# A change to a kernel

A Trainium2 kernel in Tile. Each change is traced through the code before it is run; then its result is given, and at the end why.

## The kernel

This version passes the check below. Parts that the changes do not touch are left out, as marked.

~~~python
import math
from contextlib import ExitStack
import numpy as np
import concourse.bass as bass
import concourse.tile as tile
from concourse import mybir
from concourse.masks import make_identity
from concourse._compat import with_exitstack
F32 = mybir.dt.float32
F32R = mybir.dt.float32r
BF16 = mybir.dt.bfloat16
F16 = mybir.dt.float16
I16 = mybir.dt.int16
AF = mybir.ActivationFunctionType
ALU = mybir.AluOpType
AX = mybir.AxisListType
PSUM = bass.MemoryType.PSUM
DRAM = bass.MemoryType.DRAM
B, S, HID = 4, 512, 512
NH, NS, D = 16, 8, 32
DM, DI, NST, DTR = 256, 512, 16, 16
# ... lines 22 to 27 stand in the diff
def _shape_constants():
# ... lines 29 to 38 stand in the diff
    for c in range(4):
# ... lines 40 to 49 stand in the diff
@with_exitstack
def tile_decoder_layer(
    ctx: ExitStack,
    tc: tile.TileContext,
    x: bass.AP,
# ... lines 55 to 75 left out
    wpT: bass.AP,
    cst: bass.AP,
    out: bass.AP,
):
    nc = tc.nc
# ... lines 81 to 87 stand in the diff
    nc.sync.dma_start(cs, cst)
# ... lines 89 to 105 stand in the diff
    nc.vector.memset(poshalf, 0.5)
    a_sb = const.tile([P, 4, NST], F32, name="a_sb")
    cw_sb = const.tile([P, 4, 4], F32, name="cw_sb")
# ... lines 109 to 122 stand in the diff
    nc.scalar.activation(a_sb, a_sb, AF.Exp)
    nc.vector.tensor_scalar(a_sb, a_sb, -1.0, None, ALU.mult)
    da = [const.tile([P, 2, S], F32, name=f"da{i}") for i in range(3)]
    for t in da:
        nc.gpsimd.memset(t[:, :, 0:1], 0.0)
# ... lines 128 to 137 stand in the diff
    def mamba_prep(b):
        ct = mpool.tile([P, 2, S], F32, tag="ct", name=f"ct{b}")
# ... lines 140 to 146 stand in the diff
                )
            ue = u[:, eb, :]
            nc.scalar.activation(
                ue, ps, AF.Identity, bias=cb_sb[:, eb : eb + 1], scale=cw_sb[:, eb, 3:4]
            )
            for t in (2, 1, 0):
                sh = 3 - t
                nc.vector.scalar_tensor_tensor(
                    ue[:, sh:], ps[:, : S - sh], cw_sb[:, eb, t : t + 1], ue[:, sh:], ALU.mult, ALU.add
# ... lines 156 to 167 stand in the diff
        ai = mpool.tile([P, 4, S], F32, tag="dbu", bufs=3, name=f"ai{b}")
# ... lines 169 to 200 stand in the diff
        for hf in range(2):
            dat = da[(2 * (16 * b + n) + hf) % 3]
            for i in range(2):
                eb = 2 * hf + i
                nc.scalar.activation(
                    dat[:, i, 1:], delta[:, eb, 1:], AF.Exp, scale=a_sb[:, eb, n : n + 1]
                )
            hh = h[:, 2 * hf : 2 * hf + 2, :].rearrange("p k l -> p (k l)")
# ... lines 209 to 215 stand in the diff
            yield from mamba_prep(b)
            for n in range(NST):
# ... lines 218 to 237 stand in the diff
        nc.vector.tensor_tensor(m, m, s, ALU.is_gt)
        nc.vector.tensor_tensor(s, s, a, ALU.subtract)
        nc.vector.tensor_tensor(a, a, s, ALU.add)
        nc.vector.tensor_tensor(a, a, m, ALU.mult)
        nc.vector.tensor_scalar(w.bitcast(I16), w.bitcast(I16), -0x8000, None, ALU.bitwise_and)
        nc.vector.tensor_tensor(w.bitcast(I16), w.bitcast(I16), a.bitcast(I16), ALU.bitwise_or)
        nc.sync.dma_start(dst, w3)
    bones = const.tile([P, P], BF16, name="bones")
    nc.vector.memset(bones, 0.0)
    nc.vector.memset(bones[0:64, 0:64], 1.0 / 64)
    nc.vector.memset(bones[64:128, 64:128], 1.0 / 64)
    def quant_stream(qp, psf):
        for f in range(4):
            for k in range(4):
                quant_tile(
                    qp, psf, wguT[k * P : (k + 1) * P, f * 1024 : (f + 1) * 1024], guq[k][f], f"g{k}_{f}"
                )
                yield 1.0
        for f in range(8):
            quant_tile(
                qp, psf, wpT[f * 256 : (f + 1) * 256, :].rearrange("(a p) d -> p a d", p=P), wpq[f], f"p{f}"
            )
            yield 1.0
    class Stream:
        def __init__(self, gen, total):
            self.gen, self.total, self.at, self.live = gen, total, 0.0, True
        def step(self):
            try:
                self.at += next(self.gen)
            except StopIteration:
                self.live = False
                self.at = self.total
        def advance(self, frac):
            while self.live and self.at < frac * self.total:
                self.step()
        def finish(self):
            while self.live:
                self.step()
    mam = Stream(mamba_stream(), 4 * (14 + 16 * 7.0))
    actx = ExitStack()
# ... lines 278 to 294 stand in the diff
        for k in range(4):
            raw = pool.tile([P, HID], F32, tag="raw", bufs=2, name=f"w{nm}raw{k}")
            nc.sync.dma_start(raw, w_[k * P : (k + 1) * P, :])
            nc.scalar.copy(hi[:, k, :], raw)
            nc.vector.tensor_tensor(lo[:, k, :], raw, hi[:, k, :].bitcast(F32), ALU.subtract)
        return hi, lo
    def split_x(pool, b, key):
        xhi = pool.tile([P, 4, S], F32R, tag="xhi", name=f"xhi{key}{b}")
        xlo = pool.tile([P, 4, S], F32R, tag="xlo", name=f"xlo{key}{b}")
        for k in range(4):
            raw = pool.tile([P, S], F32, tag="raw", bufs=2, name=f"xraw{key}{b}_{k}")
            nc.sync.dma_start(raw, xT[k * P : (k + 1) * P, b * S : (b + 1) * S])
            nc.scalar.copy(xhi[:, k, :], raw)
            nc.vector.tensor_tensor(xlo[:, k, :], raw, xhi[:, k, :].bitcast(F32), ALU.subtract)
        return xhi, xlo
    def mm3(ps, whi, wlo, xhi, xlo, first, last):
        nc.tensor.matmul(ps, whi, xhi, start=first, stop=False)
        nc.tensor.matmul(ps, whi, xlo, start=False, stop=False)
        nc.tensor.matmul(ps, wlo, xhi, start=False, stop=last)
    p_at = 0.0
    P_TOTAL = 4 * 38 + 4 * 80 + 4 * 85.0
# ... lines 316 to 335 stand in the diff
        dn = qk.tile([P, D], F32, name="dn")
        nc.sync.dma_start(pn, pos)
        nc.sync.dma_start(dn, dirs)
        sq2 = qk.tile([P, 2], F32, name="sq2")
        t32 = qk.tile([P, D], F32, name="t32")
        for i, v_ in enumerate((pn, dn)):
            nc.vector.tensor_tensor(t32, v_, v_, ALU.mult)
            nc.vector.tensor_reduce(sq2[:, i : i + 1], t32, AX.X, ALU.add)
        nc.gpsimd.tensor_tensor(sq2, sq2, poshalf, ALU.pow)
# ... lines 345 to 352 left out
        nc.vector.tensor_tensor(t32, pn, dn, ALU.mult)
        nc.vector.tensor_reduce(npd, t32, AX.X, ALU.add)
        nc.vector.tensor_scalar(npd, npd, -1.0, None, ALU.mult)
        nc.vector.tensor_scalar(pn, pn, -2.0, None, ALU.mult)
        pmT = qk.tile([P, P], F32, name="pmT")
        dmT = qk.tile([P, P], F32, name="dmT")
        ex = qk.tile([P, 4, D], F32, name="ex")
        for v_, dst in ((pn, pmT), (dn, dmT)):
# ... lines 361 to 367 stand in the diff
        nc.sync.dma_start(nis, lsc)
        nc.scalar.activation(nis, nis, AF.Exp)
        nc.vector.tensor_scalar(nis, nis, 0.3, 1.2, ALU.max, ALU.min)
        nc.vector.tensor_tensor(nis, nis, nis, ALU.mult)
        nc.vector.reciprocal(nis, nis)
        nc.vector.tensor_scalar(nis, nis, -0.5, None, ALU.mult)
        la = qk.tile([NH, NS], F32, name="la")
# ... lines 375 to 382 left out
        lad = dram.tile([P, 1], F32, name="lad")
        nc.sync.dma_start(lad.rearrange("(h n) o -> h (n o)", h=NH), la)
        amp = qk.tile([P, 1], F32, name="amp")
        nc.sync.dma_start(amp, lad)
        sg = qk.tile([P, 2], F32, name="sg")
        nc.sync.dma_start(sg[:, 0:1], bc(dstr, [P, 1]))
        nc.sync.dma_start(sg[:, 1:2], bc(gstr, [P, 1]))
        nc.scalar.activation(sg, sg, AF.Exp, scale=-1.0)
# ... lines 391 to 403 stand in the diff
        nc.vector.tensor_scalar(s1k, dsc, -1.0, 1.0, ALU.mult, ALU.add)
        nc.vector.tensor_tensor(s1q, s1k, amp, ALU.mult)
# ... lines 406 to 413 stand in the diff
            for c in range(4):
                r = slice(32 * c, 32 * c + 32)
                nc.tensor.matmul(tp[r, :], onesbd, sq[:, c, :], start=False, stop=True, skip_group_check=True)
            for c in range(4):
                r = slice(32 * c, 32 * c + 32)
                nc.tensor.matmul(pj[r, :], dmT[:, r], q32[:, c, :], start=True, stop=True, skip_group_check=True)
            d2 = qk.tile([P, S], F32, tag="d2", name=f"d2{nm}{b}")
            pp = qk.tile([P, S], F32, tag="pp", name=f"pp{nm}{b}")
# ... lines 422 to 428 left out
            dst = qan[b] if nm == "q" else qk.tile([P, S], F32, tag="ka", name=f"ka{b}")
            nc.vector.scalar_tensor_tensor(dst, pp, s2, d2, ALU.mult, ALU.add)
            return dst
        def qkv_stream():
            for b in range(B):
                xhi, xlo = split_x(qk, b, "q")
                yield 0.5
                ka = None
                for nm in ("q", "k"):
                    whi, wlo = whl[nm]
# ... lines 439 to 464 stand in the diff
                        ka = affinity(b, "k", q32, sq, s1k, dsc)
# ... lines 466 to 502 stand in the diff
            follow()
    with tc.tile_pool(name="att", bufs=1) as at:
        wo_sb = at.tile([P, 4, HID], F32, name="wo_sb")
        nc.sync.dma_start(wo_sb, wo.rearrange("(k p) h -> p k h", p=P))
        QS = [at.tile([97, 4, S], F32R, name=f"QS{i}") for i in range(2)]
        KS = [at.tile([97, 4, S], F32R, name=f"KS{i}") for i in range(2)]
        one_f = at.tile([97, S], F32, name="one_f")
# ... lines 510 to 514 left out
        dens = {}
        avs = {}
        def load_group(g):
            b, c = divmod(g, 4)
            nc.gpsimd.dma_start(QS[g % 2][0:96], qst[b][c].rearrange("h r f -> r h f"))
            nc.gpsimd.dma_start(KS[g % 2][0:96], kst[b][c].rearrange("h r f -> r h f"))
            vt = at.tile([P, 4, P], F32, tag="vt", bufs=2, name=f"vt{g}")
            nc.sync.dma_start(vt, vd[b][:, :, c * P : (c + 1) * P].rearrange("t p h -> p t h"))
# ... lines 523 to 538 stand in the diff
            nc.gpsimd.dma_start(
                QS[g % 2][96:97].rearrange("o h f -> o (h f)"), mrow
# ... lines 541 to 554 stand in the diff
            if kb == 0:
                avs[g] = ps_a(f"av{g}")
                if c == 0:
                    dens[b] = ps_d(f"den{b}")
            for h in range(4):
                r = slice(32 * h, 32 * h + 32)
                nc.tensor.matmul(
                    avs[g][r, :], vts[g][:, kb, r], pt[:, h, :], start=(kb == 0), stop=(kb == 3), skip_group_check=True
                )
            for h in range(4):
                r = slice(32 * h, 32 * h + 32)
                nc.tensor.matmul(
                    dens[b][r, :], onesel[:, c, :], pt[:, h, :],
                    start=(kb == 0 and c == 0), stop=(kb == 3 and c == 3), skip_group_check=True,
                )
        def att_stream():
            load_group(0)
            mx = at.tile([P, 16], F32, tag="mx", bufs=2, name="mx0")
            for h in range(4):
                score_head(0, h, mx)
            max_row(0, mx)
# ... lines 576 to 585 stand in the diff
                prev = None
                for kb in range(4):
                    pt = unit_scores(g, kb)
                    if prev is not None:
                        unit_values(g, *prev)
                    prev = (kb, pt)
                    if nx and kb < 2:
                        score_head(g + 1, 2 * kb, mx)
                        score_head(g + 1, 2 * kb + 1, mx)
# ... lines 595 to 640 stand in the diff
        quant.finish()
    actx.close()
    fp = ctx.enter_context(tc.tile_pool(name="ffn", bufs=1))
    fps = ctx.enter_context(tc.tile_pool(name="fps", bufs=1, space=PSUM))
    def ps_f(name, shape=(P, 512)):
        return fps.tile(list(shape), F32, tag="f", bufs=3, name=name)
    wgu = fp.tile([P, 4, 2 * FH], BF16, name="wgu")
# ... lines 648 to 688 stand in the diff
                tt = slice(t * P, (t + 1) * P)
# ... lines 690 to 695 stand in the diff
                nc.gpsimd.dma_start(wpt, wpq[j // 2])
            gps, ups = ps_f(f"g{b}_{j}"), ps_f(f"u{b}_{j}")
            for ps, c0 in ((gps, j * P), (ups, FH + j * P)):
                for k in range(4):
                    w_ = wgu[:, k, c0 : c0 + P]
                    nc.tensor.matmul(ps, w_, hi[:, k, :], start=(k == 0), stop=False)
                    nc.tensor.matmul(ps, w_, lo[:, k, :], start=False, stop=(k == 3))
            if pend is not None:
                proj(*pend)
# ... lines 705 to 729 stand in the diff
            nc.vector.scalar_tensor_tensor(y, acc[t], inv[:, t : t + 1], y, ALU.mult, ALU.add)
            layer_norm(fp, y, y, f"3_{b}_{t}")
            nc.sync.dma_start(out[b * S + t * P : b * S + (t + 1) * P, :], y)
        yield 2.0
# ... lines 734 to 756 stand in the diff
    "xT": lambda i: i["x"].reshape(B * S, HID).T,
    "ctxT": lambda i: i["ctx_1024"].transpose(0, 2, 1),
    "wq": lambda i: i["L0_attn_Wq"],
    "wk": lambda i: i["L0_attn_Wk"],
    "wv": lambda i: i["L0_attn_Wv"],
    "wo": lambda i: i["L0_attn_Wo"],
    "pos": lambda i: i["L0_attn_splat_positions"].reshape(P, D),
    "dirs": lambda i: i["L0_attn_splat_directions"].reshape(P, D),
# ... lines 765 to 780 left out
def kernel(**inputs):
# ... lines 782 to 786 left out
    for name, lay in _LAYOUT.items():
        a = np.ascontiguousarray(lay(raw))
        arrays[f"in_{name}_dram"] = a
        args.append(
            nc.dram_tensor(f"in_{name}_dram", a.shape, mybir.dt.from_np(a.dtype), kind="ExternalInput").ap()
        )
    args.append(nc.dram_tensor("out_0_dram", (B * S, HID), F32, kind="ExternalOutput").ap())
# ... lines 794 to 797 left out
~~~

## The check

Each version is built for the chip and then run in the instruction-level simulator with its race detector on. The run must end, and the outputs must be finite and agree with the reference within bounds. A version can fail by a data race, a semaphore race, a deadlock, NaN or inf, wrong values, a read of memory that it has not written, or a refusal by the build. The simulator fills memory that was never written with NaN and refuses most reads of bytes that still belong to an earlier tile. Tile gives a tile its slot at its first write; tiles of one tag take their slots in the order in which the code first writes them, while other ready work may be reordered; a deadlock over slots is found when the kernel is built. The race detector takes semaphore waits and drains, with what follows from them, as order. Queue order serves between TensorE's matmuls and transposes, except in the row-tile case below; on another engine it does not order a compute instruction's write after an earlier compute instruction's read, whatever the distance. It also counts as data races, when nothing orders them, two engines on one PSUM bank and 32-partition quadrant, reads included; two matmuls from different row tiles of one tiling mode into one bank and quadrant; and two Pool instructions in which different Q7 cores both read or both write the same 16 partitions, the cores being counted from each operand's start partition. A wait on an engine's compute instruction covers its earlier compute instructions. Most reads of SBUF or PSUM bytes last written under another tensor's name are refused, padding included.

## Change 1, to the kernel above

~~~diff
--- before.py
+++ after.py
@@ -22,6 +22,7 @@
 FH = 2048
 P = 128
 XS = 2048.0
+HS = 0.5 / (XS * XS)
 LN_EPS = 1e-5
 RMS_EPS = float(np.finfo(np.float32).eps)
 SM = 1.0 / math.sqrt(D)
@@ -29,10 +30,6 @@
     r = np.arange(P)
     rc, rj = r // 32, (r // 8) % 4
     m4 = (rj[:, None] == np.arange(4)[None, :]).astype(np.float32)
-    selc = np.zeros((P, 4, P), np.float32)
-    for c in range(4):
-        for j in range(4):
-            selc[32 * j + c, c, 32 * j : 32 * j + 32] = 1.0
     dmap = np.zeros((P, P), np.float32)
     dmap[r, 32 * rj + rc] = 1.0
     onesel = np.zeros((P, 4, 32), np.float32)
@@ -40,10 +37,9 @@
         onesel[:, c, c] = 1.0
     onesel[:, 0, 4:] = 1.0
     onesbd = (r[:, None] // 32 == np.arange(32)[None, :] // 8).astype(np.float32)
+    quad = (r[:, None] % 32 == 0).astype(np.float32)
     return np.ascontiguousarray(
-        np.concatenate(
-            [m4, selc.reshape(P, -1), dmap, dmap.T, onesel.reshape(P, -1), onesbd], axis=1
-        )
+        np.concatenate([m4, dmap, onesel.reshape(P, -1), onesbd, quad], axis=1)
     )
 def bc(ap, shape):
     return ap.to_broadcast(shape)
@@ -81,7 +77,7 @@
     const = ctx.enter_context(tc.tile_pool(name="const", bufs=1))
     dram = ctx.enter_context(tc.tile_pool(name="dram", bufs=1, space=DRAM))
     mpool = ctx.enter_context(tc.tile_pool(name="mam", bufs=1))
-    mps = ctx.enter_context(tc.tile_pool(name="mps", bufs=1, space=PSUM))
+    psum = {}
     ident = const.tile([P, P], F32, name="ident")
     make_identity(nc, ident)
     cs = const.tile([P, cst.shape[1]], F32, name="cs")
@@ -89,17 +85,15 @@
     o = 0
     m4 = cs[:, o : o + 4]
     o += 4
-    selc0 = cs[:, o : o + 512]
-    o += 512
     dmap = cs[:, o : o + P]
-    o += P
-    sel20 = cs[:, o : o + P]
     o += P
     onesel = cs[:, o : o + P].rearrange("p (c m) -> p c m", c=4)
     o += P
     onesbd = cs[:, o : o + 32]
-    ones1 = const.tile([P, 1], F32, name="ones1")
-    nc.vector.memset(ones1, 1.0)
+    o += 32
+    quad = cs[:, o : o + 1]
+    ones32 = const.tile([P, 32], F32, name="ones32")
+    nc.vector.memset(ones32, 1.0)
     neghalf = const.tile([P, 4], F32, name="neghalf")
     nc.vector.memset(neghalf, -0.5)
     poshalf = const.tile([P, 2], F32, name="poshalf")
@@ -109,14 +103,24 @@
     cb_sb = const.tile([P, 4], F32, name="cb_sb")
     dtb_sb = const.tile([P, 4], F32, name="dtb_sb")
     dsk_sb = const.tile([P, 4], F32, name="dsk_sb")
-    xp_sb = const.tile([P, 4, 48], F32, name="xp_sb")
-    dt_sb = const.tile([DTR, DI], F32, name="dt_sb")
+    xp_sb = const.tile([P, 4, P], F32, name="xp_sb")
+    dt_sb = const.tile([80, DI], F32R, name="dt_sb")
     inp_sb = const.tile([P, 2, DI], F32, name="inp_sb")
     nc.sync.dma_start(inp_sb, inpT.rearrange("(k p) e -> p k e", p=P))
     nc.sync.dma_start(cw_sb, cw.rearrange("(k p) t -> p k t", p=P))
     nc.sync.dma_start(cb_sb, cb.rearrange("(k p) o -> p (k o)", p=P))
-    nc.sync.dma_start(xp_sb, xpT.rearrange("(k p) m -> p k m", p=P))
-    nc.sync.dma_start(dt_sb, dtT)
+    nc.gpsimd.memset(xp_sb, 0.0)
+    xpv = xpT.rearrange("(k p) m -> p k m", p=P)
+    for r_ in range(3):
+        nc.sync.dma_start(xp_sb[:, :, 32 * r_ : 32 * r_ + DTR], xpv[:, :, :DTR])
+    nc.sync.dma_start(xp_sb[:, :, 96:], xpv[:, :, DTR:])
+    with tc.tile_pool(name="dtset", bufs=1) as dtp:
+        dtr = dtp.tile([80, DI], F32, name="dtr")
+        nc.gpsimd.memset(dtr, 0.0)
+        for r_ in range(3):
+            nc.sync.dma_start(dtr[32 * r_ : 32 * r_ + DTR, :], dtT)
+        nc.scalar.copy(dt_sb, dtr)
+        nc.vector.tensor_tensor(dt_sb[64:80, :], dtr[64:80, :], dt_sb[64:80, :].bitcast(F32), ALU.subtract)
     nc.sync.dma_start(dtb_sb, dtb.rearrange("(k p) o -> p (k o)", p=P))
     nc.sync.dma_start(dsk_sb, dskip.rearrange("(k p) o -> p (k o)", p=P))
     nc.sync.dma_start(a_sb, alog.rearrange("(k p) n -> p k n", p=P))
@@ -128,10 +132,16 @@
     qst = [[dram.tile([4, 96, S], F32, name=f"qst{b}_{c}") for c in range(4)] for b in range(B)]
     kst = [[dram.tile([4, 96, S], F32, name=f"kst{b}_{c}") for c in range(4)] for b in range(B)]
     vd = [dram.tile([4, P, HID], F32, name=f"vd{b}") for b in range(B)]
-    xdd = [dram.tile([48, S], F32, name=f"xdd{b}") for b in range(B)]
+    xdd = [dram.tile([32, S], F32, name=f"xdd{b}") for b in range(B)]
     accd = [dram.tile([4, P, S], F32, name=f"accd{b}") for b in range(B)]
     x1d = [dram.tile([4, P, HID], F32, name=f"x1d{b}") for b in range(B)]
     x2d = [dram.tile([4, P, HID], F32, name=f"x2d{b}") for b in range(B)]
+    x2hd = [dram.tile([P, 4, S], F16, name=f"x2hd{b}") for b in range(B)]
+    x2ld = [dram.tile([P, 4, S], F16, name=f"x2ld{b}") for b in range(B)]
+    d1d = [dram.tile([P, S], F32, name=f"d1d{b}") for b in range(B)]
+    d2d = [dram.tile([P, S], F32, name=f"d2d{b}") for b in range(B)]
+    r1d = [dram.tile([4, 4, S], F32, name=f"r1d{b}") for b in range(B)]
+    r2d = [dram.tile([4, 4, S], F32, name=f"r2d{b}") for b in range(B)]
     guq = [[dram.tile([P, 1024], BF16, name=f"guq{k}_{f}") for f in range(4)] for k in range(4)]
     wpq = [dram.tile([P, 2, 512], BF16, name=f"wpq{f}") for f in range(8)]
     mst = {}
@@ -140,7 +150,7 @@
         nc.sync.dma_start(ct, ctxT[b].rearrange("(k p) l -> p k l", p=P))
         u = mpool.tile([P, 4, S], F32, tag="u", name=f"u{b}")
         for eb in range(4):
-            ps = mps.tile([P, S], F32, tag="m", name=f"xin{b}_{eb}")
+            ps = psum["m"](f"xin{b}_{eb}")
             for k in range(2):
                 nc.tensor.matmul(
                     ps, inp_sb[:, k, eb * P : (eb + 1) * P], ct[:, k, :], start=(k == 0), stop=(k == 1)
@@ -156,12 +166,15 @@
                 )
             yield 2.0
         nc.scalar.activation(u, u, AF.Silu)
-        xps = mps.tile([48, S], F32, tag="m", name=f"xps{b}")
+        xps = psum["m"](f"xps{b}")
         for eb in range(4):
             nc.tensor.matmul(xps, xp_sb[:, eb, :], u[:, eb, :], start=(eb == 0), stop=(eb == 3))
-        xd = mpool.tile([48, S], F32, tag="xd", name=f"xd{b}")
-        nc.scalar.copy(xd, xps)
-        nc.sync.dma_start(xdd[b], xd)
+        xd = mpool.tile([80, S], F32R, tag="xd", name=f"xd{b}")
+        nc.scalar.copy(xd, xps[0:80, :])
+        nc.vector.tensor_tensor(xd[32:48, :], xps[32:48, :], xd[32:48, :].bitcast(F32), ALU.subtract)
+        xbc = mpool.tile([P, S], F32, tag="e", bufs=2, name=f"xbc{b}")
+        nc.scalar.copy(xbc[96:, :], xps[96:, :])
+        nc.sync.dma_start(xdd[b], xbc[96:, :])
         yield 2.0
         delta = mpool.tile([P, 4, S], F32, tag="delta", name=f"delta{b}")
         du = mpool.tile([P, 4, S], F32, tag="du", name=f"du{b}")
@@ -169,32 +182,29 @@
         for eb in range(4):
             nc.scalar.activation(ai[:, eb, :], u[:, eb, :], AF.Copy, scale=dsk_sb[:, eb : eb + 1])
         nc.sync.dma_start(accd[b].rearrange("k p l -> p k l"), ai)
-        es, ms = [], []
         for eb in range(4):
-            ps = mps.tile([P, S], F32, tag="m", name=f"dps{b}_{eb}")
-            nc.tensor.matmul(ps, dt_sb[:, eb * P : (eb + 1) * P], xd[0:DTR, :], start=True, stop=True)
+            ps = psum["m"](f"dps{b}_{eb}")
+            nc.tensor.matmul(ps, dt_sb[:, eb * P : (eb + 1) * P], xd, start=True, stop=True)
             e = mpool.tile([P, S], F32, tag="e", bufs=2, name=f"e{b}_{eb}")
-            m = mpool.tile([P, S], F32, tag="mx", bufs=2, name=f"m{b}_{eb}")
             db = dtb_sb[:, eb : eb + 1]
+            m, w = du[:, eb, :], delta[:, eb, :]
             nc.scalar.activation(e, ps, AF.Abs, bias=db)
             nc.vector.tensor_scalar(m, ps, db, 0.0, ALU.add, ALU.max)
             nc.scalar.activation(e, e, AF.Exp, scale=-1.0)
-            de = delta[:, eb, :]
-            nc.vector.tensor_scalar(de, e, 1.0, None, ALU.add)
-            nc.vector.scalar_tensor_tensor(e, de, 1.0, e, ALU.subtract, ALU.subtract)
+            nc.vector.tensor_scalar(w, e, 1.0, None, ALU.add)
+            nc.vector.scalar_tensor_tensor(e, w, 1.0, e, ALU.subtract, ALU.subtract)
             nc.gpsimd.tensor_tensor(m, m, e, ALU.subtract)
-            es.append(e)
-            ms.append(m)
-            nc.scalar.activation(de, de, AF.Ln)
-            nc.gpsimd.tensor_tensor(de, de, m, ALU.add)
-            nc.vector.tensor_tensor(du[:, eb, :], de, u[:, eb, :], ALU.mult)
             yield 2.0
+        nc.scalar.activation(delta, delta, AF.Ln)
+        nc.gpsimd.tensor_tensor(delta, delta, du, ALU.add)
+        nc.vector.tensor_tensor(du, delta, u, ALU.mult)
+        yield 2.0
         mst[b] = (delta, du)
     def mamba_step(b, n):
         delta, du = mst[b]
         bct = mpool.tile([P, 2, S], F32, tag="bc", bufs=2, name=f"bc{b}_{n}")
         nc.sync.dma_start(
-            bct, bc(xdd[b][DTR + n : 48 : NST, :].unsqueeze(0), [P, 2, S])
+            bct, bc(xdd[b][n:32:NST, :].unsqueeze(0), [P, 2, S])
         )
         h = mpool.tile([P, 4, S], F32, tag="dbu", bufs=3, name=f"h{b}_{n}")
         nc.gpsimd.tensor_tensor(h, du, bc(bct[:, 0:1, :], [P, 4, S]), ALU.mult)
@@ -209,7 +219,8 @@
             nc.vector.tensor_tensor_scan(
                 hh, dat.rearrange("p k l -> p (k l)"), hh, 0.0, ALU.mult, ALU.add
             )
-        nc.vector.tensor_tensor(h, h, bc(bct[:, 1:2, :], [P, 4, S]), ALU.mult)
+            hc = h[:, 2 * hf : 2 * hf + 2, :]
+            nc.vector.tensor_tensor(hc, hc, bc(bct[:, 1:2, :], [P, 2, S]), ALU.mult)
         nc.gpsimd.dma_start(accd[b].rearrange("k p l -> p k l"), h, accum_op=ALU.add)
     def mamba_stream():
         for b in range(B):
@@ -218,20 +229,60 @@
                 mamba_step(b, n)
                 yield 7.0
             mdone.add(b)
-    mdone = set()
+    mdone, xdone, gdone = set(), set(), set()
+    def layer_norm(pool, dst, src, key):
+        st = pool.tile([P, 6], F32, tag="lnst", bufs=2, name=f"lnst{key}")
+        mv = pool.tile([P, 2], F32, tag="lnmv", bufs=2, name=f"lnmv{key}")
+        rs = pool.tile([P, 1], F32, tag="lnrs", bufs=2, name=f"lnrs{key}")
+        nc.vector.bn_stats(st, src)
+        nc.vector.bn_aggr(mv, st)
+        nc.vector.tensor_scalar(rs, mv[:, 1:2], LN_EPS, None, ALU.add)
+        nc.gpsimd.tensor_tensor(rs, rs, neghalf[:, 0:1], ALU.pow)
+        nc.vector.tensor_scalar(dst, src, mv[:, 0:1], rs, ALU.subtract, ALU.mult)
+    def gate(b):
+        yg = mpool.tile([P, 4, S], F32, tag="dbu", bufs=3, name=f"yg{b}")
+        nc.sync.dma_start(yg, accd[b].rearrange("k p l -> p k l"))
+        z = mpool.tile([P, 4, S], F32, tag="u", name=f"z{b}")
+        nc.sync.dma_start(z, x1d[b].rearrange("k p l -> p k l"))
+        nc.scalar.activation(z, z, AF.Silu)
+        nc.gpsimd.tensor_tensor(yg, yg, z, ALU.mult)
+        for lb in range(4):
+            ll = slice(lb * P, (lb + 1) * P)
+            ps = psum["m"](f"yT{b}_{lb}")
+            for eb in range(4):
+                nc.tensor.transpose(ps[:, eb * P : (eb + 1) * P], yg[:, eb, ll], ident)
+            x2 = mpool.tile([P, HID], F32, tag="e", bufs=2, name=f"x2_{b}_{lb}")
+            nc.sync.dma_start(x2, x1d[b][lb])
+            nc.vector.tensor_tensor(x2, x2, ps, ALU.add)
+            layer_norm(mpool, x2, x2, f"2_{b}_{lb}")
+            nc.sync.dma_start(x2d[b][lb], x2)
+            pt = psum["m"](f"x2T{b}_{lb}")
+            for k in range(4):
+                nc.tensor.transpose(pt[:, k * P : (k + 1) * P], x2[:, k * P : (k + 1) * P], ident)
+            pv = pt.rearrange("p (k l) -> p k l", k=4)
+            hi = mpool.tile([P, 4, P], F16, tag="x2hi", name=f"x2hi{b}_{lb}")
+            lo = mpool.tile([P, 4, P], F16, tag="x2lo", name=f"x2lo{b}_{lb}")
+            nc.scalar.activation(hi, pv, AF.Copy, scale=XS)
+            nc.vector.scalar_tensor_tensor(lo, pv, XS, hi, ALU.mult, ALU.subtract)
+            nc.sync.dma_start(x2hd[b][:, :, ll], hi)
+            nc.sync.dma_start(x2ld[b][:, :, ll], lo)
+        gdone.add(b)
+    def gate_ready():
+        for b in range(B):
+            if b in mdone and b in xdone and b not in gdone:
+                gate(b)
     def quant_tile(qp, psf, src, dst, key):
         w = qp.tile([P, 1024], BF16, tag="qw", bufs=1, name=f"qw{key}")
         w3 = w if len(src.shape) == 2 else w.rearrange("p (a b) -> p a b", a=src.shape[1])
         nc.gpsimd.dma_start(w3, src)
         a = qp.tile([P, 1024], BF16, tag="qa", name=f"qa{key}")
-        nc.vector.tensor_scalar(a.bitcast(I16), w.bitcast(I16), 0x7FFF, None, ALU.bitwise_and)
-        ps = psf(f"qps{key}")
+        nc.scalar.activation(a, w, AF.Abs)
+        s = qp.tile([P, 1024], BF16, tag="qs", name=f"qs{key}")
         for i in range(2):
-            nc.tensor.matmul(
-                ps[:, i, :], bones, a[:, i * 512 : (i + 1) * 512], start=True, stop=True
-            )
-        s = qp.tile([P, 1024], BF16, tag="qs", name=f"qs{key}")
-        nc.scalar.copy(s.rearrange("p (a b) -> p a b", a=2), ps)
+            ps = psf(f"qps{key}_{i}")
+            cc = slice(i * 512, (i + 1) * 512)
+            nc.tensor.matmul(ps, bones, a[:, cc], start=True, stop=True)
+            nc.scalar.copy(s[:, cc], ps)
         nc.vector.tensor_scalar(s, s, 1e-8, None, ALU.max)
         m = qp.tile([P, 1024], BF16, tag="qm", name=f"qm{key}")
         nc.vector.tensor_scalar(m, a, 2.0, None, ALU.mult)
@@ -278,17 +329,17 @@
     apool = actx.enter_context(tc.tile_pool(name="attk", bufs=1))
     qan = [apool.tile([P, S], F32, name=f"qan{b}") for b in range(B)]
     kvm = [apool.tile([P, P], F32, name=f"kvm{b}") for b in range(B)]
-    selc = apool.tile([P, 4, P], F32, name="selc")
-    sel2 = apool.tile([P, P], F32, name="sel2")
+    blend = apool.tile([P, 2], F32, name="blend")
     qpool = actx.enter_context(tc.tile_pool(name="qnt", bufs=1))
     aps = actx.enter_context(tc.tile_pool(name="aps", bufs=1, space=PSUM))
-    def ps_s(name):
-        return aps.tile([P, 2, 512], F32, tag="s", bufs=2, name=name)
-    def ps_a(name, shape=(P, 512)):
-        return aps.tile(list(shape), F32, tag="av", bufs=2, name=name)
-    def ps_d(name, shape=(P, 512)):
-        return aps.tile(list(shape), F32, tag="den", bufs=1, name=name)
-    quant = Stream(quant_stream(qpool, ps_s), 24.0)
+    def ps_b(name, shape=(P, 512)):
+        return aps.tile(list(shape), F32, tag="b", bufs=5, name=name)
+    def ps_a(name):
+        return aps.tile([P, 512], F32, tag="av", name=name)
+    def ps_d(name):
+        return aps.tile([P, 512], F32, tag="den", name=name)
+    psum["m"] = lambda name: aps.tile([P, 512], F32, tag="m", name=name)
+    quant = Stream(quant_stream(qpool, ps_b), 24.0)
     def split_weight(pool, nm, w_):
         hi = pool.tile([P, 4, HID], F32R, name=f"w{nm}hi")
         lo = pool.tile([P, 4, HID], F32R, name=f"w{nm}lo")
@@ -316,20 +367,33 @@
     def follow():
         mam.advance(max(0.0, (p_at + 30.0) / (P_TOTAL - 60.0)))
         quant.advance(min(1.0, p_at / 380.0))
+        gate_ready()
+    def inverse_rows(pool, den, scratch, dst, eps, scale, key):
+        ds_ = pool.tile([P, S], F32, tag="dsb", name=f"dsb{key}")
+        nc.scalar.copy(ds_, den)
+        nc.sync.dma_start(scratch, ds_)
+        q_ = pool.tile([P, 64], F32, tag="dq", name=f"dq{key}")
+        nc.sync.dma_start(
+            q_, scratch.rearrange("(j r) (k f) -> j r k f", j=4, f=64)[:, 0:4]
+        )
+        if eps:
+            nc.vector.tensor_scalar(q_, q_, eps, None, ALU.add)
+        nc.vector.reciprocal(q_, q_)
+        nc.vector.tensor_scalar(q_, q_, scale, None, ALU.mult)
+        nc.sync.dma_start(dst.rearrange("j c (k f) -> j c k f", f=64), q_)
     with tc.tile_pool(name="vproj", bufs=1) as vp:
         vhi, vlo = split_weight(vp, "v", wv)
         for b in range(B):
             xhi, xlo = split_x(vp, b, "v")
-            for tp_ in range(2):
-                ps = ps_s(f"vps{b}_{tp_}")
-                for i in range(2):
-                    tt = slice((2 * tp_ + i) * P, (2 * tp_ + i + 1) * P)
-                    for k in range(4):
-                        mm3(ps[:, i, :], xhi[:, k, tt], xlo[:, k, tt], vhi[:, k, :], vlo[:, k, :], k == 0, k == 3)
-                v32 = vp.tile([P, 2, HID], F32, tag="v32", bufs=2, name=f"v32_{b}_{tp_}")
+            for t in range(4):
+                ps = ps_b(f"vps{b}_{t}")
+                tt = slice(t * P, (t + 1) * P)
+                for k in range(4):
+                    mm3(ps, xhi[:, k, tt], xlo[:, k, tt], vhi[:, k, :], vlo[:, k, :], k == 0, k == 3)
+                v32 = vp.tile([P, HID], F32, tag="v32", bufs=3, name=f"v32_{b}_{t}")
                 nc.scalar.copy(v32, ps)
-                nc.sync.dma_start(vd[b][2 * tp_ : 2 * tp_ + 2].rearrange("t p h -> p t h"), v32)
-                p_at += 5.2
+                nc.sync.dma_start(vd[b][t], v32)
+                p_at += 2.6
                 follow()
     with tc.tile_pool(name="qkv", bufs=1) as qk:
         pn = qk.tile([P, D], F32, name="pn")
@@ -361,7 +425,7 @@
             nc.vector.tensor_tensor(
                 ex, bc(m4.unsqueeze(2), [P, 4, D]), bc(v_.unsqueeze(1), [P, 4, D]), ALU.mult
             )
-            pst = ps_a("exps", (P, P))
+            pst = ps_b("exps", (P, P))
             nc.tensor.transpose(pst, ex.rearrange("p a b -> p (a b)"), ident)
             nc.vector.tensor_copy(dst, pst)
         nis = qk.tile([P, 1], F32, name="nis")
@@ -391,13 +455,8 @@
         nc.vector.tensor_scalar(sg, sg, 1.0, None, ALU.add)
         nc.vector.reciprocal(sg, sg)
         dsc = sg[:, 0:1]
-        blend = qk.tile([P, 2], F32, name="blend")
         nc.vector.tensor_scalar(blend[:, 0:1], sg[:, 1:2], 0.1, 0.05, ALU.mult, ALU.min)
         nc.vector.tensor_scalar(blend[:, 1:2], blend[:, 0:1], -1.0, 1.0, ALU.mult, ALU.add)
-        nc.vector.tensor_scalar(sel2, sel20, blend[:, 0:1], None, ALU.mult)
-        nc.vector.tensor_scalar(
-            selc.rearrange("p a b -> p (a b)"), selc0, blend[:, 1:2], None, ALU.mult
-        )
         s1k = qk.tile([P, 1], F32, name="s1k")
         s1q = qk.tile([P, 1], F32, name="s1q")
         s2q = qk.tile([P, 1], F32, name="s2q")
@@ -406,8 +465,8 @@
         nc.vector.tensor_tensor(s2q, dsc, amp, ALU.mult)
         whl = {nm: split_weight(qk, nm, w_) for nm, w_ in (("q", wq), ("k", wk))}
         def affinity(b, nm, q32, sq, s1, s2):
-            tp = ps_a(f"tp{nm}{b}")
-            pj = ps_a(f"pj{nm}{b}")
+            tp = ps_b(f"tp{nm}{b}")
+            pj = ps_b(f"pj{nm}{b}")
             for c in range(4):
                 r = slice(32 * c, 32 * c + 32)
                 nc.tensor.matmul(tp[r, :], pmT[:, r], q32[:, c, :], start=True, stop=False, skip_group_check=True)
@@ -439,26 +498,21 @@
                     q32 = qk.tile([P, 4, S], F32, tag="q32", name=f"{nm}32_{b}")
                     sq = qk.tile([P, 4, S], F32, tag="sq", name=f"{nm}sq_{b}")
                     st = qst[b] if nm == "q" else kst[b]
-                    for cp in range(2):
-                        ps = ps_s(f"{nm}ps{b}_{cp}")
-                        for i in range(2):
-                            c = 2 * cp + i
-                            cc = slice(c * P, (c + 1) * P)
-                            for k in range(4):
-                                mm3(ps[:, i, :], whi[:, k, cc], wlo[:, k, cc], xhi[:, k, :], xlo[:, k, :], k == 0, k == 3)
-                        c2 = slice(2 * cp, 2 * cp + 2)
-                        nc.scalar.copy(q32[:, c2, :], ps)
-                        nc.gpsimd.tensor_tensor(sq[:, c2, :], q32[:, c2, :], q32[:, c2, :], ALU.mult)
-                        for i in range(2):
-                            hi = qk.tile([P, S], F32R, tag="hi", bufs=3, name=f"{nm}hi{b}_{cp}_{i}")
-                            lo = qk.tile([P, S], F32R, tag="lo", bufs=3, name=f"{nm}lo{b}_{cp}_{i}")
-                            nc.scalar.copy(hi, ps[:, i, :])
-                            nc.vector.tensor_tensor(lo, ps[:, i, :], hi.bitcast(F32), ALU.subtract)
-                            d_ = st[2 * cp + i]
-                            pieces = (hi, lo, hi) if nm == "q" else (hi, hi, lo)
-                            for r, pc in enumerate(pieces):
-                                nc.sync.dma_start(d_[:, 32 * r : 32 * r + 32, :], pc.bitcast(F32))
-                        yield 5.2
+                    for c in range(4):
+                        ps = ps_b(f"{nm}ps{b}_{c}")
+                        cc = slice(c * P, (c + 1) * P)
+                        for k in range(4):
+                            mm3(ps, whi[:, k, cc], wlo[:, k, cc], xhi[:, k, :], xlo[:, k, :], k == 0, k == 3)
+                        hi = qk.tile([P, S], F32R, tag="hi", bufs=3, name=f"{nm}hi{b}_{c}")
+                        lo = qk.tile([P, S], F32R, tag="lo", bufs=3, name=f"{nm}lo{b}_{c}")
+                        nc.scalar.copy(hi, ps)
+                        nc.scalar.copy(q32[:, c, :], ps)
+                        nc.scalar.activation(sq[:, c, :], ps, AF.Square)
+                        nc.vector.tensor_tensor(lo, ps, hi.bitcast(F32), ALU.subtract)
+                        pieces = (hi, lo, hi) if nm == "q" else (hi, hi, lo)
+                        for r, pc in enumerate(pieces):
+                            nc.sync.dma_start(st[c][:, 32 * r : 32 * r + 32, :], pc.bitcast(F32))
+                        yield 2.6
                     if nm == "q":
                         affinity(b, "q", q32, sq, s1q, s2q)
                     else:
@@ -466,37 +520,35 @@
                     yield 3.0
                 ksum = qk.tile([P, 1], F32, tag="ksum", name=f"ksum{b}")
                 nc.vector.tensor_reduce(ksum, ka, AX.X, ALU.add)
-                kt_ps = ps_a(f"ktps{b}")
+                kt_ps = ps_b(f"ktps{b}")
                 for t in range(4):
                     nc.tensor.transpose(kt_ps[:, t * P : (t + 1) * P], ka[:, t * P : (t + 1) * P], ident)
                 kaT = qk.tile([P, 4, P], F32, tag="kaT", name=f"kaT{b}")
                 nc.scalar.copy(kaT.rearrange("p a b -> p (a b)"), kt_ps)
-                kv = ps_d(f"kv{b}", (P, P))
+                kv = ps_b(f"kv{b}", (P, P))
                 for t in range(4):
                     v32 = qk.tile([P, HID], F32, tag="raw", bufs=2, name=f"vre{b}_{t}")
                     nc.sync.dma_start(v32, vd[b][t])
                     for c in range(4):
                         r = slice(32 * c, 32 * c + 32)
                         nc.tensor.matmul(
-                            kv[r, :], kaT[:, t, r], v32[:, c * P : (c + 1) * P],
+                            kv[:, r], v32[:, c * P : (c + 1) * P], kaT[:, t, r],
                             start=(t == 0), stop=(t == 3), skip_group_check=True,
                         )
                 nc.vector.tensor_tensor(
-                    kvm[b].rearrange("p (a d) -> p a d", a=4),
-                    kv.rearrange("p (a d) -> p a d", a=4),
-                    bc(m4.unsqueeze(2), [P, 4, D]),
+                    kvm[b].rearrange("p (c m) -> p c m", c=4),
+                    kv.rearrange("p (c m) -> p c m", c=4),
+                    bc(onesbd.unsqueeze(1), [P, 4, 32]),
                     ALU.mult,
                 )
                 kd = qk.tile([P, P], F32, tag="kd", name=f"kd{b}")
                 nc.vector.tensor_scalar(kd, dmap, ksum, None, ALU.mult)
-                dps = ps_a(f"den2_{b}")
+                dps = ps_b(f"den2_{b}")
                 nc.tensor.matmul(dps, kd, qan[b], start=True, stop=True)
-                r2 = qk.tile([P, S], F32, tag="d2", name=f"r2_{b}")
-                nc.vector.tensor_scalar(r2, dps, 1e-8, None, ALU.add)
-                nc.vector.reciprocal(r2, r2)
-                rps = ps_a(f"r2ps{b}")
-                nc.tensor.matmul(rps, sel2, r2, start=True, stop=True)
-                nc.vector.tensor_tensor(qan[b], qan[b], rps, ALU.mult)
+                inverse_rows(qk, dps, d2d[b], r2d[b], 1e-8, blend[:, 0:1], f"2_{b}")
+                rb = qk.tile([P, S], F32, tag="d2", name=f"r2b{b}")
+                nc.sync.dma_start(rb, bc(r2d[b].rearrange("j c f -> c j f").unsqueeze(2), [4, 4, NS, S]))
+                nc.gpsimd.tensor_tensor(qan[b], qan[b], rb, ALU.mult)
                 yield 2.0
         for cst_ in qkv_stream():
             p_at += cst_
@@ -523,16 +575,12 @@
             vts[g] = vt
         def score_head(g, h, mx):
             q_, k_ = QS[g % 2], KS[g % 2]
-            for hf in range(2):
-                ps = ps_s(f"sc{g}_{h}_{hf}")
-                for i in range(2):
-                    qb = 2 * hf + i
-                    nc.tensor.matmul(
-                        ps[:, i, :], q_[0:96, h, qb * P : (qb + 1) * P], k_[0:96, h, :], start=True, stop=True
-                    )
-                nc.vector.tensor_reduce(mx[:, 4 * h + 2 * hf : 4 * h + 2 * hf + 2], ps, AX.X, ALU.max)
+            for qb in range(4):
+                ps = ps_b(f"sc{g}_{h}_{qb}")
+                nc.tensor.matmul(ps, q_[0:96, h, qb * P : (qb + 1) * P], k_[0:96, h, :], start=True, stop=True)
+                nc.vector.tensor_reduce(mx[:, 4 * h + qb : 4 * h + qb + 1], ps, AX.X, ALU.max)
         def max_row(g, mx):
-            mps_ = ps_a(f"mxT{g}", (16, P))
+            mps_ = ps_b(f"mxT{g}", (16, P))
             nc.tensor.transpose(mps_, mx, ident)
             mrow = at.tile([16, P], F32R, tag="mrow", bufs=2, name=f"mrow{g}")
             nc.scalar.activation(mrow, mps_, AF.Copy, scale=-1.0)
@@ -541,14 +589,12 @@
             )
         def unit_scores(g, kb):
             pt = at.tile([P, 4, S], F32, tag="pt", bufs=2, name=f"pt{g}_{kb}")
-            for hp in range(2):
-                ps = ps_s(f"st{g}_{kb}_{hp}")
-                for i in range(2):
-                    h = 2 * hp + i
-                    nc.tensor.matmul(
-                        ps[:, i, :], KS[g % 2][:, h, kb * P : (kb + 1) * P], QS[g % 2][:, h, :], start=True, stop=True
-                    )
-                nc.scalar.activation(pt[:, 2 * hp : 2 * hp + 2, :], ps, AF.Exp, scale=SM)
+            for h in range(4):
+                ps = ps_b(f"st{g}_{kb}_{h}")
+                nc.tensor.matmul(
+                    ps, KS[g % 2][:, h, kb * P : (kb + 1) * P], QS[g % 2][:, h, :], start=True, stop=True
+                )
+                nc.scalar.activation(pt[:, h, :], ps, AF.Exp, scale=SM)
             return pt
         def unit_values(g, kb, pt):
             b, c = divmod(g, 4)
@@ -576,10 +622,11 @@
             yield 4.0
             load_group(1)
             ao = None
+            tail = None
             for g in range(16):
                 b, c = divmod(g, 4)
                 if c == 0:
-                    ao = at.tile([P, 4, S], F32, tag="ao", name=f"ao{b}")
+                    ao = at.tile([P, 4, S], F32, tag="ao", bufs=2, name=f"ao{b}")
                 nx = g + 1 < 16
                 if nx:
                     mx = at.tile([P, 16], F32, tag="mx", bufs=2, name=f"mx{g + 1}")
@@ -595,46 +642,45 @@
                     if nx and kb == 2:
                         max_row(g + 1, mx)
                     yield 3.8
+                    if tail is not None:
+                        yield next(tail, 0.0)
                 unit_values(g, *prev)
                 if g + 2 < 16:
                     load_group(g + 2)
                 nc.scalar.copy(ao[:, c, :], avs[g])
                 if c == 3:
-                    yield from att_out(b, ao)
+                    tail = att_out(b, ao)
+                    yield next(tail)
+            for c_ in tail:
+                yield c_
         def att_out(b, ao):
-            r1 = at.tile([P, S], F32, tag="r1", name=f"r1_{b}")
-            nc.vector.reciprocal(r1, dens[b])
+            inverse_rows(at, dens[b], d1d[b], r1d[b], 0.0, blend[:, 1:2], f"1_{b}")
+            kw_ps = ps_b(f"kw{b}")
             for c in range(4):
-                rp = ps_a(f"rp{b}_{c}")
-                nc.tensor.matmul(rp, selc[:, c, :], r1, start=True, stop=True)
-                nc.vector.tensor_tensor(ao[:, c, :], ao[:, c, :], rp, ALU.mult)
-                np_ = ps_a(f"gs{b}_{c}")
-                nc.tensor.matmul(
-                    np_, kvm[b][32 * c : 32 * c + 32, :], qan[b][32 * c : 32 * c + 32, :], start=True, stop=True
-                )
-                nc.vector.tensor_tensor(ao[:, c, :], ao[:, c, :], np_, ALU.add)
-            yield 7.0
+                r = slice(32 * c, 32 * c + 32)
+                nc.tensor.matmul(kw_ps[r, :], kvm[b][:, r], wo_sb[:, c, :], start=True, stop=True)
+            kw = at.tile([P, HID], F32, tag="kw", name=f"kw{b}")
+            nc.scalar.copy(kw, kw_ps)
+            for c in range(4):
+                rb = at.tile([P, S], F32, tag="rb", bufs=2, name=f"rb{b}_{c}")
+                nc.sync.dma_start(rb, bc(r1d[b][:, c, :].unsqueeze(1), [4, 32, S]))
+                nc.vector.tensor_tensor(ao[:, c, :], ao[:, c, :], rb, ALU.mult)
+            yield 1.0
+            yield 0.0
             for t in range(4):
-                wps = ps_a(f"wo{b}_{t}")
+                wps = ps_b(f"wo{b}_{t}")
+                tt = slice(t * P, (t + 1) * P)
+                nc.tensor.matmul(wps, qan[b][:, tt], kw, start=True, stop=False)
                 for c in range(4):
-                    nc.tensor.matmul(
-                        wps, ao[:, c, t * P : (t + 1) * P], wo_sb[:, c, :], start=(c == 0), stop=(c == 3)
-                    )
+                    nc.tensor.matmul(wps, ao[:, c, tt], wo_sb[:, c, :], start=False, stop=(c == 3))
                 xr = at.tile([P, HID], F32, tag="xr", bufs=2, name=f"xr{b}_{t}")
                 nc.sync.dma_start(xr, x[b * S + t * P : b * S + (t + 1) * P, :])
                 nc.vector.tensor_tensor(xr, xr, wps, ALU.add)
                 layer_norm(at, xr, xr, f"1_{b}_{t}")
                 nc.sync.dma_start(x1d[b][t], xr)
-                yield 3.5
-        def layer_norm(pool, dst, src, key):
-            st = pool.tile([P, 6], F32, tag="lnst", bufs=2, name=f"lnst{key}")
-            mv = pool.tile([P, 2], F32, tag="lnmv", bufs=2, name=f"lnmv{key}")
-            rs = pool.tile([P, 1], F32, tag="lnrs", bufs=2, name=f"lnrs{key}")
-            nc.vector.bn_stats(st, src)
-            nc.vector.bn_aggr(mv, st)
-            nc.vector.tensor_scalar(rs, mv[:, 1:2], LN_EPS, None, ALU.add)
-            nc.gpsimd.tensor_tensor(rs, rs, neghalf[:, 0:1], ALU.pow)
-            nc.vector.tensor_scalar(dst, src, mv[:, 0:1], rs, ALU.subtract, ALU.mult)
+                if t == 3:
+                    xdone.add(b)
+                yield 4.3
         for cst_ in att_stream():
             p_at += cst_
             follow()
@@ -648,41 +694,14 @@
     for f in range(4):
         for k in range(4):
             nc.sync.dma_start(wgu[:, k, f * 1024 : (f + 1) * 1024], guq[k][f])
-    x2t = {}
-    def pre_stream(b):
-        yg = fp.tile([P, 4, S], F32, tag="yg", name=f"yg{b}")
-        nc.sync.dma_start(yg, accd[b].rearrange("k p l -> p k l"))
-        for eb in range(4):
-            z = fp.tile([P, S], F32, tag="z", bufs=2, name=f"z{b}_{eb}")
-            nc.sync.dma_start(z, x1d[b][eb])
-            nc.scalar.activation(z, z, AF.Silu)
-            nc.gpsimd.tensor_tensor(yg[:, eb, :], yg[:, eb, :], z, ALU.mult)
-        yield
-        hi = fp.tile([P, 4, S], F16, tag="x2hi", bufs=2, name=f"x2hi{b}")
-        lo = fp.tile([P, 4, S], F16, tag="x2lo", bufs=2, name=f"x2lo{b}")
-        for lb in range(4):
-            ll = slice(lb * P, (lb + 1) * P)
-            ps = ps_f(f"yT{b}_{lb}")
-            for eb in range(4):
-                nc.tensor.transpose(ps[:, eb * P : (eb + 1) * P], yg[:, eb, ll], ident)
-            x2 = fp.tile([P, HID], F32, tag="x2", bufs=2, name=f"x2_{b}_{lb}")
-            nc.sync.dma_start(x2, x1d[b][lb])
-            nc.vector.tensor_tensor(x2, x2, ps, ALU.add)
-            layer_norm(fp, x2, x2, f"2_{b}_{lb}")
-            nc.sync.dma_start(x2d[b][lb], x2)
-            yield
-            pt = ps_f(f"x2T{b}_{lb}")
-            for k in range(4):
-                nc.tensor.transpose(pt[:, k * P : (k + 1) * P], x2[:, k * P : (k + 1) * P], ident)
-            pv = pt.rearrange("p (k l) -> p k l", k=4)
-            nc.scalar.activation(hi[:, :, ll], pv, AF.Copy, scale=XS)
-            nc.vector.scalar_tensor_tensor(lo[:, :, ll], pv, XS, hi[:, :, ll], ALU.mult, ALU.subtract)
-            yield
-        x2t[b] = (hi, lo)
+    psum["m"] = ps_f
     def ffn_stream(b):
-        hi, lo = x2t[b]
+        hi = fp.tile([P, 4, S], F16, tag="x2h", bufs=2, name=f"xh{b}")
+        lo = fp.tile([P, 4, S], F16, tag="x2l", bufs=2, name=f"xl{b}")
+        nc.sync.dma_start(hi, x2hd[b])
+        nc.sync.dma_start(lo, x2ld[b])
         acc = [fps.tile([P, HID], F32, tag="acc", bufs=4, name=f"acc{b}_{t}") for t in range(4)]
-        h2 = fp.tile([P, S], F32, tag="h2", name=f"h2_{b}")
+        ssp = fps.tile([P, S], F32, tag="ss", name=f"ss{b}")
         wpt = None
         def proj(j, hh, hl, wp_):
             for t in range(4):
@@ -690,6 +709,7 @@
                 nc.tensor.matmul(acc[t], hh[:, tt], wp_, start=(j == 0), stop=False)
                 nc.tensor.matmul(acc[t], hl[:, tt], wp_, start=False, stop=(j == 15))
         pend = None
+        sqs = []
         for j in range(16):
             if j % 2 == 0:
                 wpt = fp.tile([P, 2, HID], F32R, tag="wp", bufs=3, name=f"wp{b}_{j}")
@@ -705,25 +725,31 @@
             h = fp.tile([P, S], F32, tag="h", bufs=2, name=f"h{b}_{j}")
             hh = fp.tile([P, S], F32R, tag="hh", bufs=2, name=f"hh{b}_{j}")
             hl = fp.tile([P, S], F32R, tag="hl", bufs=2, name=f"hl{b}_{j}")
-            nc.scalar.activation(h, gps, AF.Silu, scale=1.0 / XS)
-            nc.vector.tensor_tensor(h, h, ups, ALU.mult)
+            sq = fp.tile([P, S], F32, tag="sq", bufs=4, name=f"sq{b}_{j}")
+            nc.scalar.activation(h, gps, AF.Tanh, scale=0.5 / XS)
+            nc.vector.scalar_tensor_tensor(h, h, 1.0, gps, ALU.add, ALU.mult)
+            nc.vector.scalar_tensor_tensor(h, h, HS, ups, ALU.mult, ALU.mult)
             nc.scalar.copy(hh, h)
-            nc.vector.tensor_tensor(hl, h, hh.bitcast(F32), ALU.subtract)
-            if j == 0:
-                nc.scalar.activation(h2, h, AF.Square, scale=1.0 / XS)
-            else:
-                nc.scalar.activation(h, h, AF.Square, scale=1.0 / XS)
-                nc.gpsimd.tensor_tensor(h2, h2, h, ALU.add)
+            nc.gpsimd.tensor_tensor(hl, h, hh.bitcast(F32), ALU.subtract)
+            nc.scalar.activation(sq, h, AF.Square)
+            sqs.append(sq)
+            if j % 4 == 3:
+                for i, q_ in enumerate(sqs):
+                    nc.tensor.matmul(
+                        ssp[32 * i : 32 * i + 32, :], ones32, q_, start=(j == 3), stop=(j == 15), skip_group_check=True
+                    )
+                sqs = []
             pend = (j, hh, hl, wpt[:, j % 2, :])
             yield 5.2
         proj(*pend)
-        ss = ps_f(f"ss{b}", (P, 4))
+        sss = fp.tile([P, S], F32, tag="h", bufs=2, name=f"sss{b}")
+        nc.scalar.copy(sss, ssp)
+        sst = ps_f(f"sst{b}", (P, 4))
         for t in range(4):
-            nc.tensor.matmul(ss[:, t : t + 1], h2[:, t * P : (t + 1) * P], ones1, start=True, stop=True)
+            nc.tensor.matmul(sst[:, t : t + 1], sss[:, t * P : (t + 1) * P], quad, start=True, stop=True)
         inv = fp.tile([P, 4], F32, tag="inv", bufs=2, name=f"inv{b}")
-        nc.vector.tensor_scalar(inv, ss, 1.0 / FH, RMS_EPS, ALU.mult, ALU.add)
+        nc.vector.tensor_scalar(inv, sst, 1.0 / FH, RMS_EPS, ALU.mult, ALU.add)
         nc.gpsimd.tensor_tensor(inv, inv, neghalf, ALU.pow)
-        nc.vector.tensor_scalar(inv, inv, 1.0 / XS, None, ALU.mult)
         for t in range(4):
             y = fp.tile([P, HID], F32, tag="y", bufs=2, name=f"y{b}_{t}")
             nc.sync.dma_start(y, x2d[b][t])
@@ -734,23 +760,12 @@
     def need(b):
         while b not in mdone:
             mam.step()
-    need(0)
-    for _ in pre_stream(0):
-        pass
+        gate_ready()
     for b in range(B):
-        pre = None
-        for i, cst_ in enumerate(ffn_stream(b)):
+        need(b)
+        for cst_ in ffn_stream(b):
             p_at += cst_
-            mam.advance(max(0.0, (p_at + 30.0) / (P_TOTAL - 60.0)))
-            if b + 1 < B:
-                if i == 5:
-                    need(b + 1)
-                    pre = pre_stream(b + 1)
-                if pre is not None:
-                    next(pre, None)
-        if pre is not None:
-            for _ in pre:
-                pass
+            follow()
     mam.finish()
 _LAYOUT = {
     "x": lambda i: i["x"].reshape(B * S, HID),
~~~

### Trace

1. The hunks in order.
   - `HS` is added; `selc`/`sel20` leave `cst` and `quad` enters it.
   - Pool `mps` goes; `psum["m"]` is a replaceable allocator.
   - `ones32`, a 128-column `xp_sb` and an 80-row F32R `dt_sb` (through pool `dtset`) are new.
   - `xdd` becomes [32, S]; DRAM tiles `x2hd`, `x2ld`, `d1d`, `d2d`, `r1d`, `r2d` are new.
   - `mamba_prep` takes PSUM tag "m", hi/lo rows and whole-tile Ln/add/mult; its yields change.
   - `mamba_step` splits the C multiply per half.
   - `gate(b)` and `gate_ready` are new, using tags "dbu", "u", "e", "x2hi", "x2lo" and PSUM "m".
   - `quant_tile`, the V and QK projections, the scores and affinity use one-bank "b" tiles.
   - `inverse_rows` replaces the selector matmuls; `att_out` becomes a deferred `tail`.
   - The FFN loads `x2hd`/`x2ld`, uses Tanh, and sums squares into `ssp`.

2. Constants. The concat gives m4 4, dmap 128, onesel 128, onesbd 32, quad 1, which is 293 columns. The unpacking offsets are 0, 4, 132, 260 and 292. They match, and `cs` takes its width from `cst.shape[1]`.

3. PSUM banks. In `aps`, "b" 5, "av" 1, "den" 1 and "m" 1 make 8, and `mps` is gone. In `fps`, "f" 3, "acc" 4 and "ss" 1 make 8. `psum["m"] = ps_f` is set after `actx.close()`, so no later "m" request goes to the closed pool.

4. The dt split. Do the 80 rows line up? `xp_sb` columns 0:16, 32:48 and 64:80 hold the dt weights, the gaps are zeroed by `nc.gpsimd.memset(xp_sb, 0.0)`, and 96:128 takes the 32 B/C columns. `xd` holds hi, lo, hi; `dt_sb` holds hi, hi, lo. The product is hi·hi + lo·hi + hi·lo. Rows 16:32 and 48:64 are zero on both sides, since `xp_sb` and `dtr` are memset first. Only rows 96: of `xbc` are written and only those are read. `xdd[b][n:32:NST, :]` takes rows n and n+16. Correct.

5. Softplus. `m` lives in `du` and `w` in `delta`; Ln, then add `du`, then `du = delta*u`. Each read follows a write under the same name, and the arithmetic equals the old per-block form.

6. When can `gate(b)` be emitted relative to the mamba stream? In `mamba_stream`, `mdone.add(b)` runs only when the generator is resumed after the last `yield 7.0`. The loop then enters `yield from mamba_prep(b + 1)` and stops at its first `yield 2.0`. So for b < 3 the moment `mdone` gains b, `u{b+1}` has only its eb=0 block. `follow()` calls `gate_ready()` after `mam.advance`. The question is whether `xdone` already holds b then.

7. Numbers. Prep yields 4·2 + 2 + 4·2 + 2 = 20, steps 16·7 = 112, so 132 per b. `mam.total` is 4·126 = 504, and the target is (p_at+30)/752·504, since P_TOTAL = 812.
   V adds 16·2.6 = 41.6. Each qkv b adds 0.5 + 2·(4·2.6+3) + 2 = 29.3, so 117.2 in all. Attention starts at 158.8 and adds 4.
   Group b=0 takes 4·15.2 = 60.8, giving 223.6, and the first tail yield gives 224.6. The tail then interleaves: t=3 is emitted in g=5 near p_at 256.5. At the following `follow` p_at is 260.8, the target is 194.9 and `mam.at` is 201, so mamba step work of b=1 is under way and prep(1) is complete. `gate(0)` is safe there: `u1` is read last by `du`'s multiply, already emitted.

8. For b=1, four groups plus the 18.2 tail add 79, so `xdone(1)` comes near p_at 340, target about 248. b=1's steps end at 264, so `mdone` lacks 1. `gate(1)` therefore waits for `mdone`, reached when the target first passes 264, p_at about 364. Increments of p_at in attention are at most 4.3, or 2.9 in mamba units, so that advance makes one or two steps, to 266 or 268 out of prep(2)'s range 264 to 284. `gate_ready()` then emits `gate(1)` inside prep(2). The margin, 16 units, is far beyond rounding. `gate(2)` meets prep(3) likewise, as `xdone(2)` comes near 301 against 396.

9. What does `gate(1)` need there? `z = mpool.tile([P, 4, S], F32, tag="u", ...)`: tag "u" has the pool's `bufs=1`, and `u2` holds that slot, first written by eb=0's Identity activation. The write `nc.sync.dma_start(z, ...)` waits for `u2`'s release, which depends on all accessors of `u2`, including eb=1..3, `nc.scalar.activation(u, u, AF.Silu)` and the xps matmuls, all emitted later.

10. Could those later accessors be scheduled past the waiting DMA? Other ready work may be reordered, so the name order alone does not close a cycle. But eb=1 of prep(2) needs `ps = psum["m"](f"xin2_1")`, tag "m", one slot. `gate(1)` has already written, in code order, `ps = psum["m"](f"yT1_0")`. First writes within a tag keep code order, so xin2_1 (or xin2_2 if two steps ran) cannot be first written before yT1_0. yT1_0 transposes `yg`, which comes from `nc.gpsimd.tensor_tensor(yg, yg, z, ALU.mult)` and so needs `z`. The cycle: z → release of u2 → remaining xin2 blocks → slot "m" after yT1_0 → yg → z. Nothing breaks it.

11. Remaining places, briefly. `yg` on "dbu" with three slots: each `h` ends in its accumulating DMA, already emitted, so no cycle. `kv[:, r]` runs four starts in different columns of one bank, interleaved over t: at t=0 c=1 `start` clears the bank's bits for c=0's columns, so t=1 c=0 would overwrite, by the Trainium skill's account of two open groups in one bank and quadrant. That is a second fault, in values, met only if the kernel runs. The `ssp` rows use different quadrants. `ao` has two buffers for the deferred tail.

12. Ranking. The slot cycle is fixed by the emitted order, does not depend on timing, and is met at the build, ahead of any numeric result from `kv`. The forecast is that the build stops with a deadlock over tags "u" and "m" when `gate(1)` is traced inside `mamba_prep(2)`.

Verdict before the run: it deadlocks (chance of passing: 4 in 100).

### Result

The version deadlocked.

~~~text
DeadlockException: Deadlock detected!
Tile ct3_6883 (needed by I-6884, InstDMACopy from kernel.py::150) is waiting for a slot of tag 'ct' of pool 'mam' (bufs=1); all of that tag's slots are held by ct2_4939.
Tile x2_1_2_5037 (needed by I-5038, InstDMACopy from kernel.py::255) is waiting for a slot of tag 'e' of pool 'mam' (bufs=2); all of that tag's slots are held by x2_1_0_4981, x2_1_1_5009.
Tile z1_4972 (needed by I-4973, InstDMACopy from kernel.py::246) is waiting for a slot of tag 'u' of pool 'mam' (bufs=1); all of that tag's slots are held by u2_4941.
Tile wp0_6_6449 (needed by I-6450, InstDMACopy from kernel.py::716) is waiting for a slot of tag 'wp' of pool 'ffn' (bufs=3); all of that tag's slots are held by wp0_0_6192, wp0_2_6271, wp0_4_6362.
Tile y0_2_7053 (needed by I-7054, InstDMACopy from kernel.py::755) is waiting for a slot of tag 'y' of pool 'ffn' (bufs=2); all of that tag's slots are held by y0_0_7029, y0_1_7041.
If the tiles on a line above must be live at the same time, raise bufs= for their tag or give some of them another tag.
  line 809, in kernel: with tile.TileContext(nc) as tc:
~~~

## Trying a fix

Steps 9 and 10 found it: z1_4972 wants tag 'u' (bufs=1), held by u2_4941; x2_1_2_5037, behind x2_1_0_4981 and x2_1_1_5009, and ct3_6883 behind ct2_4939 follow from that. Tag "dbu" suits z; step 11's kv fault is mended too.

~~~diff
--- before.py
+++ after.py
@@ -243,5 +243,5 @@
         yg = mpool.tile([P, 4, S], F32, tag="dbu", bufs=3, name=f"yg{b}")
         nc.sync.dma_start(yg, accd[b].rearrange("k p l -> p k l"))
-        z = mpool.tile([P, 4, S], F32, tag="u", name=f"z{b}")
+        z = mpool.tile([P, 4, S], F32, tag="dbu", bufs=3, name=f"z{b}")
         nc.sync.dma_start(z, x1d[b].rearrange("k p l -> p k l"))
         nc.scalar.activation(z, z, AF.Silu)
@@ -527,11 +527,11 @@
                 nc.scalar.copy(kaT.rearrange("p a b -> p (a b)"), kt_ps)
                 kv = ps_b(f"kv{b}", (P, P))
-                for t in range(4):
-                    v32 = qk.tile([P, HID], F32, tag="raw", bufs=2, name=f"vre{b}_{t}")
-                    nc.sync.dma_start(v32, vd[b][t])
-                    for c in range(4):
-                        r = slice(32 * c, 32 * c + 32)
+                for c in range(4):
+                    r = slice(32 * c, 32 * c + 32)
+                    for t in range(4):
+                        v32 = qk.tile([P, P], F32, tag="raw", bufs=2, name=f"vre{b}_{c}_{t}")
+                        nc.sync.dma_start(v32, vd[b][t][:, c * P : (c + 1) * P])
                         nc.tensor.matmul(
-                            kv[:, r], v32[:, c * P : (c + 1) * P], kaT[:, t, r],
+                            kv[:, r], v32, kaT[:, t, r],
                             start=(t == 0), stop=(t == 3), skip_group_check=True,
                         )
~~~

At every yield of the mamba stream the "dbu" tiles have all their uses emitted, so `yg` and `z` take two of its three slots without waiting for later code, and the tag's size stays. With c outermost, each `kv` column group ends before the next `start` clears the bank's bits; v32 is loaded in 16 pieces. The risk is another fault that the deadlock hid, such as a race or a space total with left-out lines, so passing is likely but not certain. Chance of passing: 72 in 100.

The patched version was refused by the build.

~~~text
ValueError: Unable to balance aps with more than 3 dims for APs r2b0_1298 and r2d0_186 with shapes [128, 1, 1, 512] and [4, 4, 8, 512]; aps [[512, 128], [1, 1], [1, 1], [1, 512]] and [[512, 4], [2048, 4], [0, 8], [1, 512]]
  Generated at kernel.py:550
  line 809, in kernel: with tile.TileContext(nc) as tc:
~~~

### A second try, on top of the first

The first try's fault is gone: no tile waits for a slot now, and a refusal that the deadlock hid shows. The message is about the load of r2b0_1298 from r2d0_186. The source, `r2d[b].rearrange("j c f -> c j f").unsqueeze(2)` broadcast to [4, 4, NS, S], has steps 512, 2048, 0 and 1 with counts 4, 4, 8 and 512. No two neighbours fold, since 512 is not 4 times 2048 and the step 0 repeats, so four dims remain where three are allowed. Change 1 added this DMA. A repair has to drop one dim and keep row 32c + 8j + s equal to `r2d[b][j, c]`. One DMA per c gives [4, 8, 512] into 32 rows, as `att_out` already loads its `rb`. In `inverse_rows` the 4-dim views can fold: r and k step 512 and 64, with k counting 8.

~~~diff
--- before.py
+++ after.py
@@ -548,5 +548,6 @@
                 inverse_rows(qk, dps, d2d[b], r2d[b], 1e-8, blend[:, 0:1], f"2_{b}")
                 rb = qk.tile([P, S], F32, tag="d2", name=f"r2b{b}")
-                nc.sync.dma_start(rb, bc(r2d[b].rearrange("j c f -> c j f").unsqueeze(2), [4, 4, NS, S]))
+                for c in range(4):
+                    nc.sync.dma_start(rb[32 * c : 32 * c + 32, :], bc(r2d[b][:, c, :].unsqueeze(1), [4, NS, S]))
                 nc.gpsimd.tensor_tensor(qan[b], qan[b], rb, ALU.mult)
                 yield 2.0
~~~

Each load now has a source of three dims, steps 2048, 0 and 1, and fills rows 32c to 32c + 31, so the four cover all 128 rows before `qan[b]` is multiplied. The other views of four dims fold to three or fewer. What remains is the risk of a fault that neither earlier run reached: a race, a read of unwritten bytes or wrong values in the rewritten softplus, attention or FFN. That keeps the odds moderate. Chance of passing: 70 in 100.

The patched version passed the check.

The run confirms that both refusals are gone; nothing was run on a chip. The patch cures the fault for the check: `z` no longer waits for `u2`. `yg` and `z` now take two of the three "dbu" slots that the `h` tiles use, and `rb` and `v32` load in more pieces. The second try said that no tile waits for a slot now; tiles of one tag still wait for each other's slots, but no longer in a cycle.

## Why change 1 failed

A tile that needs a slot waits for every accessor of the tile holding it, those written later included. First writes within a tag keep code order, as the check states, so a cycle closes when such an accessor needs a slot that the waiting helper takes earlier in the code and can fill or free only after its own wait. Before the change `pre_stream` took its `z` from pool "ffn" and its PSUM from `ps_f`, while the mamba stream kept to "mam" and `mps`. A half-written prep then shared no slot with it.

The second fault has its own rule, given by the build's refusal: a DMA whose access patterns still need more than three dims after balancing cannot be built. Before the change the matmul with `sel2` spread the reciprocals over the partitions, so no DMA had to do so. Loading one c at a time takes the outer c dim out of the pattern.

On a chip. The build stops while the instructions are being ordered, so no program exists and nothing reaches a chip.

The trace in hindsight. The forecast was right about the deadlock. Steps 6 to 10 decided it: p_at reaches 366.4, the target is 265.7, so `mam.at` goes from 264 to 266, one block into prep(2). Moving `z` alone ended the deadlock, as the `kv` and `rb` hunks touch none of the tags named. That confirms the u link. The message does not name 'm', but its line on ct3 bears out step 10's link: ct2 is still held, and its only readers are the xin2 matmuls, which take a slot of no tag but "m". Step 11 passed over tag "e": `gate(1)` writes its four `x2` tiles there ahead of prep(2)'s `xbc` and `e` tiles, on which the `du` multiply, the last read of `u2`, depends, so 'e' can close the loop as well. Step 12 was wrong about the moment: the build did not stop while `gate(1)` was traced. The message comes from the `with tile.TileContext(nc) as tc:` line and names tiles that the code writes much later, such as wp0_6 and y0_2. The trace did not count the dims of the `r2d` broadcast, which the build refused once the deadlock was gone. Step 11's second fault, `kv[:, r]`, was mended in the patched version. The Trainium skill's rule that a start clears the bits of the whole bank in the quadrants written speaks against the old lines; whether the check would have caught the loss is not shown.

To carry over. When a change lets one generator's helper be emitted between another generator's yields and both take slots of the same tags, list at each resume point which live tile still has accessors unwritten, whether the helper can need that tile's slot, and whether those accessors need a slot that the helper takes first and cannot fill or free before its own wait ends. Count, too, the dims of each new DMA that cannot fold.
